# A change to a kernel

A Trainium2 kernel in raw Bass. Each change is traced through the code before it is run; then its result is given, and at the end why.

## The inputs

From the reference program:

~~~python
kernel_name = 'mk_decoder_preln_d1_seqx_r8_eb07d1'
~~~

The reference program's inputs, by name, type and shape:

~~~text
x: float32 [4, 256, 256]
ctx_2048: float32 [4, 512, 256]
mask_1xSxS2_ff0: float32 [1, 256, 512]
L0_attn_W_DKV: float32 [256, 64]
L0_attn_b_DKV: float32 [64]
L0_attn_W_UK: float32 [64, 256]
L0_attn_b_UK: float32 [256]
L0_attn_W_UV: float32 [64, 256]
L0_attn_b_UV: float32 [256]
L0_attn_W_DQ: float32 [256, 64]
L0_attn_b_DQ: float32 [64]
L0_attn_W_UQ: float32 [64, 256]
L0_attn_b_UQ: float32 [256]
L0_attn_W_QR: float32 [64, 64]
L0_attn_b_QR: float32 [64]
L0_attn_W_KR: float32 [256, 64]
L0_attn_b_KR: float32 [64]
L0_xattn_Wq: float32 [256, 2048]
L0_xattn_bq: float32 [2048]
L0_xattn_Wk: float32 [256, 512]
L0_xattn_bk: float32 [512]
L0_xattn_Wv: float32 [256, 512]
L0_xattn_bv: float32 [512]
L0_xattn_Wo: float32 [2048, 256]
L0_xattn_qn_w: float32 [128]
L0_xattn_kn_w: float32 [128]
L0_ffn_gate_w: float32 [15, 256]
L0_ffn_w1: float32 [15, 176, 256]
L0_ffn_w2: float32 [15, 256, 176]
L0_ffn_w3: float32 [15, 176, 256]
L0_ffn_sw1: float32 [176, 256]
L0_ffn_sw2: float32 [256, 176]
L0_ffn_sw3: float32 [176, 256]
~~~

## The kernel

This version passes the check below. Parts that the changes do not touch are left out, as marked.

~~~python
from contextlib import ExitStack
import numpy as np
import concourse.bass as bass
from concourse import mybir
F32 = mybir.dt.float32
F32R = mybir.dt.float32r
ALU = mybir.AluOpType
ACT = mybir.ActivationFunctionType
X = mybir.AxisListType.X
P = 128
B, T, D = 4, 256, 256
NT = B * T // P
TB = T // P
C = D // P
LN_EPS = 1e-5
NH, DC = 16, 64
DH, DR = D // NH, DC // NH
DQ = DH + DR
HW = 64
KS = 3 * DQ
KM = KS + 2
VW = 32
NP = NH // 2
SA_SCALE = float(DQ) ** -0.5
SE, XH, KV, HD = 512, 16, 4, 128
KT_ = SE // P
GR = XH // KV
GW = GR * HD
RMS_EPS = 1e-6
XSCALE = float(HD) ** -0.5
NE, INTER = 15, 176
IH = INTER // 2
EW = 16
XG = 4
NSLOT = (2 * B * T - NE) // P + NE
FINITE_LOW = -3.0e38
def xattn_tasks():
    tasks = {}
    def put(slot, *task):
        tasks.setdefault(slot, []).append(task)
# ... lines 41 to 66 left out
EVACUATED = ("CT", "XT", "KP", "VP", "QP", "KT", "QT")
def layer(nc, x, ctx_in, mask, W_DKV, b_DKV, W_UK, b_UK, W_UV, b_UV, W_DQ, b_DQ, W_UQ, b_UQ, W_QR, b_QR,
          W_KR, b_KR, Wq, bq, Wk, bk, Wv, bv, Wo, qn_w, kn_w, gate_wT, w13T, w2T, rope_cs, out):
    es = ExitStack()
    with es:
        def sb(name, shape, dt=F32, stack=es):
            return stack.enter_context(nc.sbuf_tensor(name, shape, dt))
        def sem(name):
            return es.enter_context(nc.semaphore(name))
        ps = [es.enter_context(nc.psum_tensor(f"bank{i}", [P, 512], F32)) for i in range(8)]
        xs = sb("xs", [P, NT, D])
        ident = sb("ident", [P, P])
        OFF_K, OFF_V, OFF_Q, W_COLS = 0, C * KV * HD, 2 * C * KV * HD, 2 * C * KV * HD + C * XH * HD
        Wkvq = [sb(f"Wkvq{i}", [P, W_COLS], F32R) for i in "hl"]
        bias_hl = sb("bias_hl", [98, 2, 512], F32R)
        ones2 = sb("ones2", [98, P], F32R)
        stats = sb("stats", [P, 2, 6])
# ... lines 84 to 86 left out
        lnv = sb("lnv", [P, 16])
        r0 = sb("r0", [P, 16])
        nwt = sb("nwt", [P, 16])
        rln = sb("rln", [P, NT])
        upper = sb("upper", [P, P])
        onesf = sb("onesf", [P, P])
        iota_e = sb("iota_e", [P, EW])
        iota_t = sb("iota_t", [P, NT])
        iota_j = sb("iota_j", [P, 32])
        esA = ExitStack()
        es.enter_context(esA)
        w1 = sb("w1", [P, C, 192], F32, esA)
        w2kv = sb("w2kv", [DC, 2 * D], F32, esA)
        w2q = sb("w2q", [P, D + DC], F32, esA)
        b1 = sb("b1", [P, 192], F32, esA)
        b2 = sb("b2", [P, 832], F32, esA)
        cs = sb("cs", [P, TB, 2, 4], F32, esA)
        xn = sb("xn", [P, 2, D], F32, esA)
        xnT = sb("xnT", [P, 2, C, P], F32, esA)
        c1 = sb("c1", [P, 2, 128], F32, esA)
        rr = sb("rr", [P, 3, 2, DC], F32, esA)
        cT = sb("cT", [P, 2, P], F32, esA)
        cat = sb("cat", [P, 2, 2, NH, DQ], F32, esA)
        rp1 = sb("rp1", [P, 2 * NH, DR], F32, esA)
        rp2 = sb("rp2", [P, 2 * NH, DR], F32, esA)
        qks = sb("qks", [P, 2, 2, NH, HW], F32R, esA)
        wraw = sb("wraw", [P, 2, 512], F32, esA)
        braw = sb("braw", [6, 512], F32, esA)
        bsp = [sb(f"bsp{i}", [6, 512], F32R, esA) for i in "hl"]
        qkw = sb("qkw", [P, 2], F32, esA)
        zeros = sb("zeros", [P, D], F32, esA)
        qkT = sb("qkT", [P, 2, NP, B * T], F32R, esA)
        va = sb("va", [P, NT, NH, VW], F32, esA)
        oTs = sb("oTs", [P, 2, 2 * T], F32, esA)
        mneg = sb("mneg", [P, 2, TB, NH], F32, esA)
        msp = sb("msp", [P, TB, 2, 2, NP], F32R, esA)
        mT = sb("mT", [32, 2, T], F32R, esA)
# ... lines 124 to 170 left out
        before = sb("before", [P, NT + 1, EW], F32, esF)
# ... lines 172 to 185 left out
        hT = sb("hT", [IH, 2, 2, P], F32, esF)
        ys = sb("ys", [P, 2, D], F32, esF)
        yg = [sb(f"yg{i}", [P, NT, D], F32, esF) for i in range(2)]
        esF.close()
        xg_dram = nc.dram_tensor("rows_by_slot", (NSLOT * P, D), F32, kind="Internal").ap()
        yg_dram = nc.dram_tensor("results_by_slot", (NSLOT * P, D), F32, kind="Internal").ap()
        ld_small, ld_b, ld_mask, ld_ctx, st_out, mrow = [
            sem(n) for n in ("ld_small", "ld_b", "ld_mask", "ld_ctx", "st_out", "mrow_moved")]
        act_self, dve_self, pool_self = sem("act_self"), sem("dve_self"), sem("pool_self")
        consts = sem("consts_ready")
        w_read, w_split, b_split, qkw_read = sem("w_chunk_read"), sem("w_split"), sem("b_split"), sem("qkw_read")
        var_ready, r0_ready, rln_ready = sem("var_ready"), sem("r0_ready"), sem("rln_ready")
        xn_ready, xnT_ps, xnT_ready, c_ps, c_ready, cT_ps, cT_ready, kvq_ps, cat_ready = [
            sem(n) for n in ("xn_ready", "xnT_ps", "xnT_ready", "c_ps", "c_ready", "cT_ps", "cT_ready",
                             "kvq_ps", "cat_ready")]
        kvq_read = sem("kvq_read")
        hi_ready, lo_ready, qk_ps, qkA, qkD = [sem(n) for n in ("hi_ready", "lo_ready", "qk_ps", "qk_by_act", "qk_by_dve")]
        s1_ps, s1_max, m_hi, m_lo, mT_ps, mT_ready = [
            sem(n) for n in ("s1_ps", "s1_max", "m_hi", "m_lo", "mT_ps", "mT_ready")]
        sT_ps, pTs_ready, o_ps, oTs_ready, o_rows, x1_ready = [
            sem(n) for n in ("sT_ps", "pTs_ready", "o_ps", "oTs_ready", "o_rows", "x1_ready")]
        ld_x = [sem(f"ld_x{i}") for i in range(2)]
        m_ps, ctx_hi, ctx_lo, xT_hi, xT_lo = [sem(n) for n in ("m_ps", "ctx_hi", "ctx_lo", "xT_hi", "xT_lo")]
        bias_placed, wo_high, wo_split, w_high = [sem(n) for n in ("bias_placed", "wo_high", "wo_split", "w_high")]
# ... lines 210 to 217 left out
        ld_e, zeroed, zero_src = [sem(n) for n in ("ld_experts", "xg_zeroed", "zero_src")]
# ... lines 219 to 238 left out
        def stage_slots():
            return range(NT + 4)
        TURN_BANKS = (5, 6, 7, 2)
        M_LAG, P2_LAG, PV_LAG, TURN_LAG = 17, 24, 2, 3
        UNITS = B * NH
        side = {}
        tasks = xattn_tasks()
        FIRST, LAST = min(tasks), 8 * B * KV + 7
# ... lines 247 to 259 left out
        def released(task):
            kind, *a = task
            if kind in ("KP", "QP"):
                return raw_ready, norm_unit[(kind[0], *a)] + 1
            return {"CT": lambda b, c: (ctx_lo, C * b + c + 1), "XT": lambda b: (xT_lo, b + 1),
                    "VP": lambda b, kt: (v_ready, KT_ * b + kt + 1), "KT": lambda n: (kT_lo, n + 1),
                    "QT": lambda n, qt: (qT_lo, TB * n + qt + 1)}[kind](*a)
        def products_of(s):
            return [t for t in tasks.get(s - 1, ()) if t[0] in EVACUATED]
        def other_work(s):
            return [t for t in tasks.get(s, ()) if t[0] not in EVACUATED]
        def side_bank(task):
            return ps[6 + side[task] % 2]
        block = es.enter_context(nc.Block())
        @block.sync
        def _(sp):
            sp.dma_start(xs[:, 0:TB, :], x_dram[:, 0:TB, :]).then_inc(ld_x[0], 16)
            sp.dma_start(xs[:, TB:NT, :], x_dram[:, TB:NT, :]).then_inc(ld_x[1], 16)
            w1_parts = ((0, W_DKV), (DC, W_DQ), (2 * DC, W_KR))
            for off, w in w1_parts:
                sp.dma_start(w1[:, :, off:off + DC], w.rearrange("(c p) n -> p c n", p=P)).then_inc(ld_small, 16)
            for off, v, n in ((0, b_DKV, DC), (DC, b_DQ, DC), (2 * DC, b_KR, DC)):
                sp.dma_start(b1[:, off:off + n], v.rearrange("(a n) -> a n", a=1).to_broadcast([P, n])).then_inc(ld_small, 16)
            sp.dma_start(w2kv[:, 0:D], W_UK).then_inc(ld_small, 16)
            sp.dma_start(w2kv[:, D:2 * D], W_UV).then_inc(ld_small, 16)
            sp.dma_start(w2q[DC:P, 0:D], W_UQ).then_inc(ld_small, 16)
            sp.dma_start(w2q[DC:P, D:D + DC], W_QR).then_inc(ld_small, 16)
            for off, v, n in ((0, b_UK, D), (D, b_UV, D), (2 * D, b_UQ, D), (3 * D, b_QR, DC)):
                sp.dma_start(b2[:, off:off + n], v.rearrange("(a n) -> a n", a=1).to_broadcast([P, n])).then_inc(ld_small, 16)
            sp.dma_start(cs[:], rope_cs).then_inc(ld_small, 16)
            for row, v in ((0, bq), (4, bk), (5, bv)):
                sp.dma_start(braw[row:row + v.shape[0] // 512, :], v.rearrange("(a n) -> a n", n=512)).then_inc(ld_b, 16)
            sp.dma_start(qkw[:, 0:1], qn_w.rearrange("(p a) -> p a", a=1)).then_inc(ld_b, 16)
            sp.dma_start(qkw[:, 1:2], kn_w.rearrange("(p a) -> p a", a=1)).then_inc(ld_b, 16)
            for i, (off, src) in enumerate(chunks):
                if i >= 2:
                    sp.wait_ge(w_split, i - 1)
                if i == 2:
                    sp.wait_ge(b_split, 3)
                    for j in range(6):
                        for part in range(2):
                            row = 32 * (j % 4) + part
                            sp.dma_start(bias_hl[row:row + 1, j // 4, :].bitcast(F32), bsp[part][j:j + 1, :].bitcast(F32)).then_inc(bias_placed, 16)
                sp.dma_start(wraw[:, i % 2, :], src).then_inc(ld_w[i % 2], 16)
            sp.wait_ge(zero_src, 1)
            sp.dma_start(xg_dram.rearrange("(j p) d -> p j d", p=P),
                         zeros[:].unsqueeze(1).to_broadcast([P, NSLOT, D])).then_inc(zeroed, 16)
            sp.wait_ge(s1_ps, 1)
            sp.wait_ge(w_split, len(chunks))
            sp.wait_ge(bias_placed, 16 * 12)
            sp.wait_ge(zeroed, 16)
            for i in range(2):
                sp.dma_start(wraw2[:, i, :].rearrange("p (h n) -> p h n", h=2), wo_chunks[i]).then_inc(ld_wo[i], 16)
            sp.dma_start(craw[:], ctx_in[0].rearrange("(k p) d -> p k d", p=P)).then_inc(ld_ctx, 16)
            sp.dma_start(msk[:], mask.rearrange("a (j p) e -> p (a j) e", p=P)).then_inc(ld_mask, 16)
            for b in range(B):
                if b:
                    sp.wait_ge(mrow, 64 * b)
                sp.wait_ge(mT_ready, b + 1)
                for jj in range(2):
                    for part in range(2):
                        row = jj * 16 + part * 8
                        to = 64 * jj + KS + part
                        sp.dma_start(qkT[to:to + 1, 0, :, b * T:(b + 1) * T].bitcast(F32), mT[row:row + 8, b % 2, :].bitcast(F32)).then_inc(mrow, 16)
            for b in range(1, B):
                sp.wait_ge(m_ps, side[("CT", b - 1, 1)] + 1)
                sp.dma_start(craw[:], ctx_in[b].rearrange("(k p) d -> p k d", p=P)).then_inc(ld_ctx, 16)
            sp.wait_ge(x2_ready, B)
            sp.dma_start(gw[:, :, 0:NE], gate_wT.rearrange("(c p) e -> p c e", p=P)).then_inc(ld_shared, 16)
            sp.dma_start(w13[:, NE, :, :], w13T[NE].rearrange("(c p) n -> p c n", p=P)).then_inc(ld_shared, 16)
            sp.dma_start(w2s[:, NE, :, :], w2T[NE].rearrange("(c p) n -> p c n", p=IH)).then_inc(ld_shared, 16)
            for e in range(0, NE, 5):
                sp.dma_start(w13[:, e:e + 5].rearrange("p e c n -> p (e c) n"),
                             w13T[e:e + 5].rearrange("e (c p) n -> p (e c) n", p=P)).then_inc(ld_e, 16)
                sp.dma_start(w2s[:, e:e + 5].rearrange("p e c n -> p (e c) n"),
                             w2T[e:e + 5].rearrange("e (c p) n -> p (e c) n", p=IH)).then_inc(ld_e, 16)
            xg_rows = xg_dram.rearrange("(j p) d -> p j d", p=P)
            yg_rows = yg_dram.rearrange("(j p) d -> p j d", p=P)
            def load(j, buf):
                sp.dma_start(xg[:, buf:buf + 1, :], xg_rows[:, bass.ds(j, 1), :]).then_inc(xg_ld[buf], 16)
            def store(j, par):
                sp.wait_ge(y_read, j + NT + 1)
                sp.dma_start(yg_rows[:, bass.ds(j, 1), :], ys[:, par:par + 1, :]).then_inc(y_st[par], 16)
# ... lines 343 to 355 left out
            for t in range(NT):
                sp.wait_ge(done, t + 1)
                sp.dma_start(out_dram[:, t, :], xs[:, t, :]).then_inc(st_out, 16)
            sp.wait_ge(st_out, 16 * NT)
        @block.gpsimd
        def _(pool):
            n_self = 0
            def link(ins):
                nonlocal n_self
                n_self += 1
                ins.then_inc(pool_self, 1)
                pool.wait_ge(pool_self, n_self)
            link(pool.memset(ident[:], 0.0))
            link(pool.memset(qks[:].bitcast(F32), 0.0))
            link(pool.memset(va[:], 0.0))
            pool.memset(va[:, :, :, DH:DH + 1], 1.0).then_inc(consts, 1)
            pool.affine_select(out=ident[:], in_=ident[:], compare_op=ALU.not_equal, fill=1.0, base=0,
                               pattern=[[-1, P]], channel_multiplier=1).then_inc(consts, 1)
            pool.memset(qks[:, :, 1, :, KS:KM].bitcast(F32), 1.0).then_inc(consts, 1)
            pool.memset(ones2[:].bitcast(F32), 1.0).then_inc(consts, 1)
            pool.memset(zeros[:], 0.0).then_inc(zero_src, 1)
            pool.memset(onesf[:], 1.0).then_inc(pool_self, 1)
            link(pool.memset(upper[:], 1.0))
            n_self += 1
            pool.wait_ge(pool_self, n_self)
            pool.affine_select(out=upper[:], in_=upper[:], compare_op=ALU.is_gt, fill=0.0, base=0, pattern=[[1, P]],
                               channel_multiplier=-1).then_inc(consts, 1)
            pool.iota(iota_e[:], pattern=[[1, EW]], base=0, channel_multiplier=0,
                      allow_small_or_imprecise_dtypes=True).then_inc(consts, 1)
            pool.iota(iota_t[:], pattern=[[P, NT]], base=0, channel_multiplier=0,
                      allow_small_or_imprecise_dtypes=True).then_inc(consts, 1)
            pool.iota(iota_j[:], pattern=[[1, 32]], base=0, channel_multiplier=0,
                      allow_small_or_imprecise_dtypes=True).then_inc(consts, 1)
            pool.wait_ge(ld_b, 16 * 5)
            link(pool.tensor_tensor(wqk[:], qkw[:, 0:1], qkw[:, 1:2], ALU.mult))
            pool.tensor_scalar(wqk[:], wqk[:], XSCALE, None, ALU.mult).then_inc(b_split, 1)
            pool.tensor_copy(bsp[0][:], braw[:]).then_inc(b_split, 1)
            pool.wait_ge(b_split, 2)
            pool.tensor_tensor(bsp[1][:], braw[:], bsp[0][:].bitcast(F32), ALU.subtract).then_inc(b_split, 1)
            def split_weights(i):
                off, _ = chunks[i]
                pool.wait_ge(w_high, i + 1)
                pool.tensor_tensor(Wkvq[1][:, off:off + 512], wraw[:, i % 2, :], Wkvq[0][:, off:off + 512].bitcast(F32),
                                   ALU.subtract).then_inc(w_split, 1)
# ... lines 400 to 408 left out
            def square(u, raw):
                pool.wait_ge(raw_ready, u + 1)
                if u >= 2:
                    pool.wait_ge(ss_ready, u - 1)
                pool.tensor_tensor(sq[:, u % 2, :], raw, raw, ALU.mult).then_inc(sq_ready, 1)
# ... lines 414 to 417 left out
            for s in range(FIRST, LAST):
                for kind, *a in products_of(s) + other_work(s):
# ... lines 420 to 423 left out
                    if kind == "NW":
# ... lines 425 to 427 left out
                        v = raw[:].rearrange("p k (g d) -> p (k g) d", d=HD)
                        pool.tensor_tensor(v, v, r[:].unsqueeze(2).to_broadcast([P, 4 * tiles, HD]), ALU.mult).then_inc(normed, 1)
                    if kind == "VS":
                        n, = a
# ... lines 432 to 436 left out
                        pool.tensor_tensor(vS[1][:, n % 2], src, vS[0][:, n % 2].bitcast(F32), ALU.subtract).then_inc(v_split, 1)
            pool.wait_ge(zeroed, 16)
            pool.wait_ge(xn3_ready, NT)
            pool.wait_ge(slots_ready, 1)
# ... lines 441 to 444 left out
            for par in range(2):
                pool.wait_ge(y_st[par], 16 * (NSLOT // 2))
            for t in range(NT):
                for k in range(2):
# ... lines 449 to 452 left out
        def _(act):
            n_self = 0
            def link(ins):
                nonlocal n_self
                n_self += 1
                ins.then_inc(act_self, 1)
                act.wait_ge(act_self, n_self)
            def rsqrt_guess(n, ready, at, done):
                act.wait_ge(ready, at)
                link(nc.scalar.activation(lnv[:, 0:n], ve[:, 0:n], ACT.Ln))
                nc.scalar.activation(r0[:, 0:n], lnv[:, 0:n], ACT.Exp, scale=-0.5).then_inc(done, 1)
            act.preload_act_table_set("natural_log_exp_and_others")
            rsqrt_guess(TB, var_ready, 1, r0_ready)
            rsqrt_guess(NT - TB, var_ready, 2, r0_ready)
            for k in stage_slots():
                t = k - 2
                if 0 <= t < NT:
                    act.wait_ge(cT_ps, t + 1)
                    if t >= 2:
                        act.wait_ge(kvq_ps, t - 1)
# ... lines 473 to 480 left out
                if 0 <= t < NT:
# ... lines 482 to 487 left out
                    act.copy(dst[:, 0:NH, DQ:2 * DQ], src[:, 0:NH, :])
                    act.copy(dst[:, NH:2 * NH, 2 * DQ:KS], src[:, NH:2 * NH, :]).then_inc(hi_ready, 1)
                t = k - 4
                if 0 <= t < NT:
                    for g in range(2):
                        act.wait_ge(qk_ps, 4 * t + g + 1)
                        act.copy(qkT[:, 0, 4 * g:4 * g + 4, t * P:(t + 1) * P],
                                 ps[TURN_BANKS[g]][:].rearrange("p (a n) -> p a n", a=4)).then_inc(qkA, 1)
                off, _ = chunks[k]
                act.wait_ge(ld_w[k % 2], 16 * (k // 2 + 1))
                act.copy(Wkvq[0][:, off:off + 512], wraw[:, k % 2, :]).then_inc(w_high, 1)
            for u in range(UNITS + P2_LAG + PV_LAG + 2):
                i = (u - P2_LAG) // 4
                if u % 4 == 0 and 0 <= i < len(wo_chunks):
                    if 1 <= i < len(wo_chunks) - 1:
                        act.wait_ge(wo_split, i)
                        act.dma_start(wraw2[:, (i + 1) % 2, :].rearrange("p (h n) -> p h n", h=2),
                                      wo_chunks[i + 1]).then_inc(ld_wo[(i + 1) % 2], 16)
# ... lines 506 to 508 left out
                b = (u - M_LAG + 1) // NH
                if u >= M_LAG - 1 and (u - M_LAG + 1) % NH == 0 and b < B:
                    act.wait_ge(s1_max, NH * (b + 1))
                    if b:
# ... lines 513 to 515 left out
                    if b >= 2:
                        act.wait_ge(mrow, 64 * (b - 1))
                    act.copy(mT[:, b % 2, :], ps[(17 * b + 16) % 2][0:32, 0:T]).then_inc(mT_ready, 1)
                v = u - P2_LAG
# ... lines 520 to 532 left out
            for s in range(FIRST, LAST):
# ... lines 534 to 586 left out
                if 0 <= s < 8 * B * KV:
                    act.wait_ge(S_masked, s + 1)
                    nc.scalar.activation(pb[:, s % 3, :], pb[:, s % 3, :], ACT.Exp, bias=nmax[:, s % 3:s % 3 + 1], scale=-1.0,
                                         accum_out=psm[:, s % 3:s % 3 + 1]).then_inc(exp_done, 1)
                for kind, *a in other_work(s):
                    if kind == "LNV":
                        rsqrt_guess(TB, var_ready, 3 + a[0], r0_ready)
                    if kind == "VE":
                        n = norm_chain[tuple(a)]
                        rsqrt_guess(16 if a[0] == "K" else 8, rk_var, n + 1, rk_r0)
            rsqrt_guess(NT, var_ready, 3 + B, r0_ready)
            for u in range(4):
                act.wait_ge(x3_ps, u + 1)
                act.copy(xn3T[:, u // 2, (u % 2) * 512:(u % 2 + 1) * 512], ps[u][:]).then_inc(x3_T, 1)
            act.wait_ge(lgm_ready, 1)
            nc.scalar.activation(lge[:], lg[:], ACT.Exp).then_inc(lge_ready, 1)
            def silu(i, par):
                act.wait_ge(up_ps, i + 1)
                nc.scalar.activation(sg[:, par, :], ps[2 + par][:, 0:INTER], ACT.Silu).then_inc(sg_ready, 1)
            def turn_rows(j, par):
                act.wait_ge(xg_ps, j + 1)
                act.copy(xgT[:, par].rearrange("p c n -> p (c n)"), ps[par][:, 0:D]).then_inc(xgT_ready, 1)
# ... lines 609 to 616 left out
            with act.Fori(0, NSLOT // 2 - 1) as k:
                for par in range(2):
# ... lines 619 to 621 left out
                    turn_rows(j + 1, par)
            act.wait_ge(hh_ready, NT + NSLOT - 2)
            silu(NT + NSLOT - 1, 1)
        @block.vector
        def _(dve):
            n_self = 0
            def link(ins):
                nonlocal n_self
                n_self += 1
                ins.then_inc(dve_self, 1)
                dve.wait_ge(dve_self, n_self)
            def polish(n, ready, at, r, done):
                dve.wait_ge(ready, at)
                link(dve.tensor_tensor(nwt[:, 0:n], r0[:, 0:n], r0[:, 0:n], ALU.mult))
                link(dve.tensor_tensor(nwt[:, 0:n], nwt[:, 0:n], ve[:, 0:n], ALU.mult))
                link(dve.tensor_scalar(nwt[:, 0:n], nwt[:, 0:n], -0.5, 1.5, ALU.mult, ALU.add))
                dve.tensor_tensor(r, r0[:, 0:n], nwt[:, 0:n], ALU.mult).then_inc(done, 1)
            def row_stats(tiles):
                for i, t in enumerate(tiles):
                    link(dve.bn_stats(stats[:, t % 2, :], xs[:, t, :]))
                    link(dve.bn_aggr(mv[:, t, :], stats[:, t % 2, :]))
                dve.tensor_scalar(ve[:, 0:len(tiles)], mv[:, tiles[0]:tiles[-1] + 1, 1], LN_EPS, None, ALU.add).then_inc(var_ready, 1)
            dve.wait_ge(ld_x[0], 16)
            row_stats(range(TB))
            polish(TB, r0_ready, 1, rln[:, 0:TB], rln_ready)
            dve.wait_ge(ld_x[1], 16)
            row_stats(range(TB, NT))
            polish(NT - TB, r0_ready, 2, rln[:, TB:NT], rln_ready)
            dve.wait_ge(rln_ready, 2)
            for k in stage_slots():
                t = k
                if 0 <= t < NT:
                    if t >= 2:
                        dve.wait_ge(xnT_ps, t - 1)
                    dve.tensor_scalar(xn[:, t % 2, :], xs[:, t, :], mv[:, t, 0:1], rln[:, t:t + 1], ALU.subtract,
                                      ALU.mult).then_inc(xn_ready, 1)
                t = k - 3
                if 0 <= t < NT:
                    dve.wait_ge(kvq_ps, t + 1)
                    if t >= 2:
                        dve.wait_ge(lo_ready, 2 * (t - 1))
                        dve.wait_ge(hi_ready, t - 1)
                    def heads(a):
                        return a.rearrange("p (h d) -> p h d", h=NH)
                    dve.tensor_tensor(cat[:, t % 2, 1, :, 0:DH], heads(ps[3][:, 0:D]), heads(b2[:, 0:D]), ALU.add)
                    if t == 0:
                        dve.wait_ge(consts, 1)
                    dve.tensor_tensor(va[:, t, :, 0:DH], heads(ps[3][:, D:2 * D]), heads(b2[:, D:2 * D]), ALU.add)
                    dve.tensor_tensor(cat[:, t % 2, 0, :, 0:DH], heads(ps[4][:, 0:D]), heads(b2[:, 2 * D:3 * D]), ALU.add)
                    dve.tensor_tensor(rr[:, t % 3, 0, :], ps[4][:, D:D + DC], b2[:, 3 * D:3 * D + DC],
                                      ALU.add).then_inc(kvq_read, 1)
                    dve.wait_ge(kvq_read, t + 1)
                    dve.wait_ge(c_ready, t + 1)
                    rin = rr[:, t % 3].rearrange("p a (h d) -> p (a h) d", d=DR)
                    cos4 = cs[:, t % TB, 0:1, :].to_broadcast([P, 2 * NH, DR])
                    sin4 = cs[:, t % TB, 1:2, :].to_broadcast([P, 2 * NH, DR])
                    dve.tensor_tensor(rp1[:], rin, cos4, ALU.mult)
                    link(dve.tensor_tensor(rp2[:], rin, sin4, ALU.mult))
                    co = cat[:, t % 2].rearrange("p a h d -> p (a h) d")
                    dve.tensor_tensor(co[:, :, DH:DH + 2], rp1[:, :, 0:DR:2], rp1[:, :, 1:DR:2], ALU.subtract)
                    dve.tensor_tensor(co[:, :, DH + 2:DQ], rp2[:, :, 0:DR:2], rp2[:, :, 1:DR:2], ALU.add).then_inc(cat_ready, 1)
                t = k - 1
                if 0 <= t < NT:
                    if t == 0:
                        dve.wait_ge(ld_small, 16 * 15)
                    dve.wait_ge(c_ps, t + 1)
                    if t >= 2:
                        dve.wait_ge(cT_ps, t - 1)
                    dve.tensor_tensor(rr[:, t % 3, 1, :], ps[1][:, 128:192], b1[:, 128:192], ALU.add)
                    dve.tensor_tensor(c1[:, t % 2, :], ps[1][:, 0:128], b1[:, 0:128], ALU.add).then_inc(c_ready, 1)
                t = k - 4
                if 0 <= t < NT:
                    for g in range(2, 4):
                        dve.wait_ge(qk_ps, 4 * t + g + 1)
                        dve.tensor_copy(qkT[:, 1, 4 * (g - 2):4 * (g - 2) + 4, t * P:(t + 1) * P],
                                        ps[TURN_BANKS[g]][:].rearrange("p (a n) -> p a n", a=4)).then_inc(qkD, 1)
            for u in range(UNITS + P2_LAG + PV_LAG + TURN_LAG + 1):
                if u < UNITS:
                    b, h = u // NH, u % NH
                    dve.wait_ge(s1_ps, u + 1)
                    if h == 0 and b >= 2:
                        dve.wait_ge(m_lo, b - 1)
                    dve.tensor_reduce(mneg[:, b % 2, :, h:h + 1], ps[(17 * b + h) % 2][:].rearrange("p (q k) -> p q k", q=TB),
                                      X, ALU.max, negate=True).then_inc(s1_max, 1)
                b = (u - M_LAG + 1) // NH
                if u >= M_LAG - 1 and (u - M_LAG + 1) % NH == 0 and b < B:
                    dve.wait_ge(m_hi, b + 1)
                    dve.tensor_tensor(msp[:, :, :, 1, :], mneg[:, b % 2].rearrange("p q (a j) -> p q j a", j=2),
# ... lines 710 to 721 left out
            dve.wait_ge(w_split, len(chunks))
            dve.wait_ge(bias_placed, 16 * 12)
            for s in range(FIRST, LAST):
                if s >= 5 and s % 2 == 1 and (s - 5) // 2 < B * XH:
# ... lines 726 to 728 left out
                if 0 <= s < 8 * B * KV:
                    dve.wait_ge(S_ps, s + 1)
                    if s == 0:
                        dve.wait_ge(ld_mask, 16)
                    if s >= 3:
                        dve.wait_ge(pT_ps, s - 2)
# ... lines 735 to 766 left out
                if 0 <= s - 2 < 8 * B * KV:
# ... lines 768 to 770 left out
                    dve.tensor_tensor(pT[1][:, (i // 2) % 2, :, cols], ps[2 + i % 2][:].rearrange("p (k n) -> p k n", k=KT_),
                                      pT[0][:, (i // 2) % 2, :, cols].bitcast(F32), ALU.subtract).then_inc(pT_lo, 1)
                if s >= 6 and s % 2 == 0 and (s - 6) // 2 < B * XH and ((s - 6) // 2) % XH == XH - 1:
                    h = (s - 6) // 2
                    b = h // XH
                    dve.wait_ge(wo_ps, h + 1)
                    dve.tensor_tensor(xs[:, TB * b:TB * b + TB, :], ps[5][:].rearrange("p (q d) -> p q d", q=TB),
                                      xs[:, TB * b:TB * b + TB, :], ALU.add).then_inc(x2_ready, 1)
                for kind, *a in other_work(s):
                    if kind == "LNV":
                        row_stats(range(TB * a[0], TB * a[0] + TB))
                    if kind == "LNW":
                        b, = a
                        polish(TB, r0_ready, 3 + b, rln[:, TB * b:TB * b + TB], rln_ready)
                        dve.wait_ge(rln_ready, 3 + b)
                        if b:
                            dve.wait_ge(m_ps, side[("XT", b - 1)] + 1)
                        for q in range(TB):
                            t = TB * b + q
                            dve.tensor_scalar(xnD[:, q, :], xs[:, t, :], mv[:, t, 0:1], rln[:, t:t + 1], ALU.subtract,
                                              ALU.mult).then_inc(xnD_ready, 1)
                    if kind == "SS":
# ... lines 793 to 803 left out
                    if kind == "NW":
                        n = norm_chain[tuple(a)]
                        r = rK if a[0] == "K" else rQ
                        polish(16 if a[0] == "K" else 8, rk_r0, n + 1, r[:], rk_ready)
            dve.wait_ge(x2_ready, B)
            row_stats(range(NT))
            polish(NT, r0_ready, 3 + B, rln[:], rln_ready)
            dve.wait_ge(rln_ready, 3 + B)
            for t in range(NT):
                dve.tensor_scalar(xn3[:, t, :], xs[:, t, :], mv[:, t, 0:1], rln[:, t:t + 1], ALU.subtract,
                                  ALU.mult).then_inc(xn3_ready, 1)
            def by_row(a):
                return a.unsqueeze(2).to_broadcast([P, NT, EW])
            experts = iota_e[:].unsqueeze(1).to_broadcast([P, NT, EW])
            def pick(k):
                link(dve.tensor_reduce(top[k][:], lg[:], X, ALU.max))
                link(dve.tensor_tensor(eq[:], lg[:], by_row(top[k][:]), ALU.is_equal))
                link(dve.scalar_tensor_tensor(eq[:], eq[:], -float(EW), experts, ALU.mult, ALU.add))
                link(dve.tensor_reduce(first_e[:], eq[:], X, ALU.min))
                link(dve.tensor_tensor(oh[k][:], eq[:], by_row(first_e[:]), ALU.is_equal))
            dve.wait_ge(consts, 8)
            link(dve.memset(lg[:, :, NE:EW], FINITE_LOW))
            dve.wait_ge(gate_ps, 1)
# ... lines 827 to 867 left out
            def product(i, par):
                dve.wait_ge(sg_ready, i + 1)
                dve.tensor_tensor(hh[:, par, :], ps[2 + par][:, INTER:2 * INTER], sg[:, par, :], ALU.mult).then_inc(hh_ready, 1)
            def turn_hidden(i, par):
                dve.wait_ge(h_ps, i + 1)
                dve.tensor_copy(hT[:, par].rearrange("p c n -> p (c n)"), ps[4 + par][0:IH, 0:2 * P]).then_inc(hT_ready, 1)
            def add_shared(t):
                dve.wait_ge(y_ps, t + 1)
                dve.tensor_tensor(xs[:, t, :], ps[6 + t % 2][:, 0:D], xs[:, t, :], ALU.add).then_inc(y_read, 1)
            def keep_result(j, par, stored):
                if stored is not None:
                    dve.wait_ge(y_st[par], stored)
                dve.wait_ge(y_ps, j + NT + 1)
                dve.tensor_copy(ys[:, par, :], ps[6 + par][:, 0:D]).then_inc(y_read, 1)
# ... lines 882 to 888 left out
            def two_tiles(k, stored):
                for par in range(2):
                    j = 2 * k + par + 1
                    dve.wait_ge(h_ps, j + (NT - 1))
                    product(j + NT, 1 - par)
                    keep_result(j - 1, par, stored)
                    turn_hidden(j + NT, 1 - par)
# ... lines 896 to 910 left out
        def _(pe):
            def split_product(o, lhs, rhs, first, last):
                for i, (a, b) in enumerate(((0, 0), (0, 1), (1, 0))):
                    ins = pe.matmul(o, lhs[a], rhs[b], start=first and i == 0, stop=last and i == 2, skip_group_check=True)
                return ins
            def add_bias(bank, j):
                rows = slice(32 * (j % 4), 32 * (j % 4) + 2)
                return pe.matmul(bank[:], ones2[rows, :], bias_hl[rows, j // 4, :], start=False, stop=True, skip_group_check=True)
            pe.wait_ge(consts, 4)
            for k in stage_slots():
                t = k - 3
                if 0 <= t < NT:
                    pe.wait_ge(cT_ready, t + 1)
                    if t:
                        pe.wait_ge(kvq_read, t)
                    pe.matmul(ps[3][:], cT[0:DC, t % 2, :], w2kv[:], start=True, stop=True)
                    pe.matmul(ps[4][:, 0:D + DC], cT[DC:P, t % 2, :], w2q[DC:P, :], start=True, stop=True).then_inc(kvq_ps, 1)
                t = k - 1
                if 0 <= t < NT:
                    pe.wait_ge(xnT_ready, t + 1)
                    if t == 0:
                        pe.wait_ge(ld_small, 16 * 15)
                    if t:
                        pe.wait_ge(c_ready, t)
                    for c in range(C):
                        ins = pe.matmul(ps[1][:, 0:192], xnT[:, t % 2, c, :], w1[:, c, :], start=c == 0, stop=c == C - 1)
                    ins.then_inc(c_ps, 1)
                t = k
                if 0 <= t < NT:
# ... lines 940 to 942 left out
                    for c in range(C):
                        ins = pe.transpose(ps[0][:, c * P:(c + 1) * P], xn[:, t % 2, c * P:(c + 1) * P], ident[:])
                    ins.then_inc(xnT_ps, 1)
                t = k - 2
                if 0 <= t < NT:
                    pe.wait_ge(c_ready, t + 1)
                    if t:
                        pe.wait_ge(cT_ready, t)
                    pe.transpose(ps[0][:, D:D + P], c1[:, t % 2, :], ident[:]).then_inc(cT_ps, 1)
                t = k - 4
                if 0 <= t < NT:
# ... lines 954 to 964 left out
            for u in range(UNITS + P2_LAG + PV_LAG + TURN_LAG):
# ... lines 966 to 986 left out
                if 0 <= v < UNITS:
                    b, h = v // NH, v % NH
                    lo = HW * (h % 2)
                    if h == 0:
                        pe.wait_ge(mrow, 64 * (b + 1))
                    if v >= 2:
                        pe.wait_ge(pTs_ready, v - 1)
# ... lines 994 to 1022 left out
            pe.wait_ge(w_split, len(chunks))
            pe.wait_ge(bias_placed, 16 * 12)
            STEPS = 8 * B * KV
            for s in range(FIRST, LAST):
# ... lines 1027 to 1065 left out
                for task in tasks.get(s, ()):
# ... lines 1067 to 1073 left out
                    if kind == "CT":
                        b, c = a
                        pe.wait_ge(ld_ctx, 16 * (b + 1))
                        for kt in range(KT_):
                            ins = pe.transpose(bank[:, kt * P:(kt + 1) * P], craw[:, kt, c * P:(c + 1) * P], ident[:])
# ... lines 1079 to 1127 left out
            def up(i, par, lhs, e):
                for c in range(C):
                    ins = pe.matmul(ps[2 + par][:, 0:2 * INTER], lhs[c], w13[:, e, c, :], start=c == 0, stop=c == C - 1)
                ins.then_inc(up_ps, 1)
            def turn_hidden(i, par):
                pe.wait_ge(hh_ready, i + 1)
                for c in range(2):
                    ins = pe.transpose(ps[4 + par][0:IH, c * P:(c + 1) * P], hh[:, par, c * IH:(c + 1) * IH], ident[:])
                ins.then_inc(h_ps, 1)
            def down(i, par, e):
                pe.wait_ge(hT_ready, i + 1)
                for c in range(2):
                    ins = pe.matmul(ps[6 + par][:, 0:D], hT[:, par, c, :], w2s[:, e, c, :], start=c == 0, stop=c == 1)
                ins.then_inc(y_ps, 1)
            def turn_rows(j, par, buf, ld):
                pe.wait_ge(xg_ld[buf], ld)
                for c in range(C):
                    ins = pe.transpose(ps[par][:, c * P:(c + 1) * P], xg[:, buf, c * P:(c + 1) * P], ident[:])
                ins.then_inc(xg_ps, 1)
# ... lines 1147 to 1161 left out
            def experts_of(k):
                word = pe.value_load(expi[0:1, bass.ds(k, 1)], min_val=0, max_val=EW ** (XG + 1) - 1)
                return [word // EW ** i % EW for i in range(XG + 1)]
# ... lines 1165 to 1198 left out
_INS = ["x", "ctx_2048", "mask_1xSxS2_ff0"] + ["L0_attn_" + n for n in (
    "W_DKV", "b_DKV", "W_UK", "b_UK", "W_UV", "b_UV", "W_DQ", "b_DQ", "W_UQ", "b_UQ", "W_QR", "b_QR", "W_KR", "b_KR")] + [
    "L0_xattn_" + n for n in ("Wq", "bq", "Wk", "bk", "Wv", "bv", "Wo", "qn_w", "kn_w")]
def rope_table():
    f32 = np.float32
    freqs = f32(10000.0) ** (-(np.arange(0, DR, 2, dtype=f32) / f32(DR)))
    theta = np.arange(T, dtype=f32)[:, None] * freqs[None, :]
    cos, sin = np.cos(theta), np.sin(theta)
    rows = np.stack([np.stack([cos, sin], -1).reshape(T, DR), np.stack([sin, cos], -1).reshape(T, DR)], 1)
    return np.ascontiguousarray(rows.reshape(TB, P, 2, DR).transpose(1, 0, 2, 3).astype(f32))
def kernel(**inputs):
# ... lines 1210 to 1213 left out
    def give(name, a):
        arrays[name] = a
        args.append(nc.dram_tensor(name, a.shape, mybir.dt.from_np(a.dtype), kind="ExternalInput").ap())
# ... lines 1217 to 1220 left out
    w1, w3, w2 = (np.concatenate([f[n], f["s" + n][None]]) for n in ("w1", "w3", "w2"))
# ... lines 1222 to 1224 left out
    args.append(nc.dram_tensor("out_0", (B, T, D), F32, kind="ExternalOutput").ap())
# ... lines 1226 to 1229 left out
~~~

## The check

Each version is built for the chip and then run in the instruction-level simulator with its race detector on. The run must end, and the outputs must be finite and agree with the reference within bounds. A version can fail by a data race, a semaphore race, a deadlock, NaN or inf, wrong values, a read of memory that it has not written, or a refusal by the build. The simulator fills memory that was never written with NaN and refuses most reads of bytes that still belong to an earlier tile.

## Change 1, to the kernel above

~~~diff
--- before.py
+++ after.py
@@ -11,6 +11,7 @@
 B, T, D = 4, 256, 256
 NT = B * T // P
 TB = T // P
+LN1_SETS = NT // TB
 C = D // P
 LN_EPS = 1e-5
 NH, DC = 16, 64
@@ -90,6 +91,7 @@
         rln = sb("rln", [P, NT])
         upper = sb("upper", [P, P])
         onesf = sb("onesf", [P, P])
+        zeros = sb("zeros", [P, D])
         iota_e = sb("iota_e", [P, EW])
         iota_t = sb("iota_t", [P, NT])
         iota_j = sb("iota_j", [P, 32])
@@ -114,7 +116,6 @@
         braw = sb("braw", [6, 512], F32, esA)
         bsp = [sb(f"bsp{i}", [6, 512], F32R, esA) for i in "hl"]
         qkw = sb("qkw", [P, 2], F32, esA)
-        zeros = sb("zeros", [P, D], F32, esA)
         qkT = sb("qkT", [P, 2, NP, B * T], F32R, esA)
         va = sb("va", [P, NT, NH, VW], F32, esA)
         oTs = sb("oTs", [P, 2, 2 * T], F32, esA)
@@ -189,8 +190,8 @@
         esF.close()
         xg_dram = nc.dram_tensor("rows_by_slot", (NSLOT * P, D), F32, kind="Internal").ap()
         yg_dram = nc.dram_tensor("results_by_slot", (NSLOT * P, D), F32, kind="Internal").ap()
-        ld_small, ld_b, ld_mask, ld_ctx, st_out, mrow = [
-            sem(n) for n in ("ld_small", "ld_b", "ld_mask", "ld_ctx", "st_out", "mrow_moved")]
+        ld_small, ld_down, ld_b, ld_mask, ld_ctx, st_out, mrow = [
+            sem(n) for n in ("ld_small", "ld_down", "ld_b", "ld_mask", "ld_ctx", "st_out", "mrow_moved")]
         act_self, dve_self, pool_self = sem("act_self"), sem("dve_self"), sem("pool_self")
         consts = sem("consts_ready")
         w_read, w_split, b_split, qkw_read = sem("w_chunk_read"), sem("w_split"), sem("b_split"), sem("qkw_read")
@@ -274,19 +275,11 @@
         @block.sync
         def _(sp):
             sp.dma_start(xs[:, 0:TB, :], x_dram[:, 0:TB, :]).then_inc(ld_x[0], 16)
+            for off, w in ((0, W_DKV), (DC, W_DQ), (2 * DC, W_KR)):
+                sp.dma_start(w1[:, :, off:off + DC], w.rearrange("(c p) n -> p c n", p=P)).then_inc(ld_down, 16)
+            for off, v, n in ((0, b_DKV, DC), (DC, b_DQ, DC), (2 * DC, b_KR, DC)):
+                sp.dma_start(b1[:, off:off + n], v.rearrange("(a n) -> a n", a=1).to_broadcast([P, n])).then_inc(ld_down, 16)
             sp.dma_start(xs[:, TB:NT, :], x_dram[:, TB:NT, :]).then_inc(ld_x[1], 16)
-            w1_parts = ((0, W_DKV), (DC, W_DQ), (2 * DC, W_KR))
-            for off, w in w1_parts:
-                sp.dma_start(w1[:, :, off:off + DC], w.rearrange("(c p) n -> p c n", p=P)).then_inc(ld_small, 16)
-            for off, v, n in ((0, b_DKV, DC), (DC, b_DQ, DC), (2 * DC, b_KR, DC)):
-                sp.dma_start(b1[:, off:off + n], v.rearrange("(a n) -> a n", a=1).to_broadcast([P, n])).then_inc(ld_small, 16)
-            sp.dma_start(w2kv[:, 0:D], W_UK).then_inc(ld_small, 16)
-            sp.dma_start(w2kv[:, D:2 * D], W_UV).then_inc(ld_small, 16)
-            sp.dma_start(w2q[DC:P, 0:D], W_UQ).then_inc(ld_small, 16)
-            sp.dma_start(w2q[DC:P, D:D + DC], W_QR).then_inc(ld_small, 16)
-            for off, v, n in ((0, b_UK, D), (D, b_UV, D), (2 * D, b_UQ, D), (3 * D, b_QR, DC)):
-                sp.dma_start(b2[:, off:off + n], v.rearrange("(a n) -> a n", a=1).to_broadcast([P, n])).then_inc(ld_small, 16)
-            sp.dma_start(cs[:], rope_cs).then_inc(ld_small, 16)
             for row, v in ((0, bq), (4, bk), (5, bv)):
                 sp.dma_start(braw[row:row + v.shape[0] // 512, :], v.rearrange("(a n) -> a n", n=512)).then_inc(ld_b, 16)
             sp.dma_start(qkw[:, 0:1], qn_w.rearrange("(p a) -> p a", a=1)).then_inc(ld_b, 16)
@@ -294,20 +287,15 @@
             for i, (off, src) in enumerate(chunks):
                 if i >= 2:
                     sp.wait_ge(w_split, i - 1)
-                if i == 2:
-                    sp.wait_ge(b_split, 3)
-                    for j in range(6):
-                        for part in range(2):
-                            row = 32 * (j % 4) + part
-                            sp.dma_start(bias_hl[row:row + 1, j // 4, :].bitcast(F32), bsp[part][j:j + 1, :].bitcast(F32)).then_inc(bias_placed, 16)
                 sp.dma_start(wraw[:, i % 2, :], src).then_inc(ld_w[i % 2], 16)
-            sp.wait_ge(zero_src, 1)
-            sp.dma_start(xg_dram.rearrange("(j p) d -> p j d", p=P),
-                         zeros[:].unsqueeze(1).to_broadcast([P, NSLOT, D])).then_inc(zeroed, 16)
+                sp.wait_ge(b_split, 3)
+                for j in range(6):
+                    for part in range(2):
+                        row = 32 * (j % 4) + part
+                        sp.dma_start(bias_hl[row:row + 1, j // 4, :].bitcast(F32), bsp[part][j:j + 1, :].bitcast(F32)).then_inc(bias_placed, 16)
             sp.wait_ge(s1_ps, 1)
             sp.wait_ge(w_split, len(chunks))
             sp.wait_ge(bias_placed, 16 * 12)
-            sp.wait_ge(zeroed, 16)
             for i in range(2):
                 sp.dma_start(wraw2[:, i, :].rearrange("p (h n) -> p h n", h=2), wo_chunks[i]).then_inc(ld_wo[i], 16)
             sp.dma_start(craw[:], ctx_in[0].rearrange("(k p) d -> p k d", p=P)).then_inc(ld_ctx, 16)
@@ -324,6 +312,10 @@
             for b in range(1, B):
                 sp.wait_ge(m_ps, side[("CT", b - 1, 1)] + 1)
                 sp.dma_start(craw[:], ctx_in[b].rearrange("(k p) d -> p k d", p=P)).then_inc(ld_ctx, 16)
+                if b == 1:
+                    sp.wait_ge(zero_src, 1)
+                    sp.dma_start(xg_dram.rearrange("(j p) d -> p j d", p=P),
+                                 zeros[:].unsqueeze(1).to_broadcast([P, NSLOT, D])).then_inc(zeroed, 16)
             sp.wait_ge(x2_ready, B)
             sp.dma_start(gw[:, :, 0:NE], gate_wT.rearrange("(c p) e -> p c e", p=P)).then_inc(ld_shared, 16)
             sp.dma_start(w13[:, NE, :, :], w13T[NE].rearrange("(c p) n -> p c n", p=P)).then_inc(ld_shared, 16)
@@ -366,12 +358,12 @@
                 ins.then_inc(pool_self, 1)
                 pool.wait_ge(pool_self, n_self)
             link(pool.memset(ident[:], 0.0))
+            pool.affine_select(out=ident[:], in_=ident[:], compare_op=ALU.not_equal, fill=1.0, base=0,
+                               pattern=[[-1, P]], channel_multiplier=1).then_inc(consts, 1)
             link(pool.memset(qks[:].bitcast(F32), 0.0))
+            pool.memset(qks[:, :, 1, :, KS:KM].bitcast(F32), 1.0).then_inc(consts, 1)
             link(pool.memset(va[:], 0.0))
             pool.memset(va[:, :, :, DH:DH + 1], 1.0).then_inc(consts, 1)
-            pool.affine_select(out=ident[:], in_=ident[:], compare_op=ALU.not_equal, fill=1.0, base=0,
-                               pattern=[[-1, P]], channel_multiplier=1).then_inc(consts, 1)
-            pool.memset(qks[:, :, 1, :, KS:KM].bitcast(F32), 1.0).then_inc(consts, 1)
             pool.memset(ones2[:].bitcast(F32), 1.0).then_inc(consts, 1)
             pool.memset(zeros[:], 0.0).then_inc(zero_src, 1)
             pool.memset(onesf[:], 1.0).then_inc(pool_self, 1)
@@ -462,8 +454,14 @@
                 link(nc.scalar.activation(lnv[:, 0:n], ve[:, 0:n], ACT.Ln))
                 nc.scalar.activation(r0[:, 0:n], lnv[:, 0:n], ACT.Exp, scale=-0.5).then_inc(done, 1)
             act.preload_act_table_set("natural_log_exp_and_others")
+            act.dma_start(w2kv[:, 0:D], W_UK).then_inc(ld_small, 16)
+            act.dma_start(w2kv[:, D:2 * D], W_UV).then_inc(ld_small, 16)
+            act.dma_start(w2q[DC:P, 0:D], W_UQ).then_inc(ld_small, 16)
+            act.dma_start(w2q[DC:P, D:D + DC], W_QR).then_inc(ld_small, 16)
+            for off, v, n in ((0, b_UK, D), (D, b_UV, D), (2 * D, b_UQ, D), (3 * D, b_QR, DC)):
+                act.dma_start(b2[:, off:off + n], v.rearrange("(a n) -> a n", a=1).to_broadcast([P, n])).then_inc(ld_small, 16)
+            act.dma_start(cs[:], rope_cs).then_inc(ld_small, 16)
             rsqrt_guess(TB, var_ready, 1, r0_ready)
-            rsqrt_guess(NT - TB, var_ready, 2, r0_ready)
             for k in stage_slots():
                 t = k - 2
                 if 0 <= t < NT:
@@ -496,6 +494,8 @@
                 off, _ = chunks[k]
                 act.wait_ge(ld_w[k % 2], 16 * (k // 2 + 1))
                 act.copy(Wkvq[0][:, off:off + 512], wraw[:, k % 2, :]).then_inc(w_high, 1)
+                if k % TB == 0 and k // TB + 1 < LN1_SETS:
+                    rsqrt_guess(TB, var_ready, k // TB + 2, r0_ready)
             for u in range(UNITS + P2_LAG + PV_LAG + 2):
                 i = (u - P2_LAG) // 4
                 if u % 4 == 0 and 0 <= i < len(wo_chunks):
@@ -590,11 +590,11 @@
                                          accum_out=psm[:, s % 3:s % 3 + 1]).then_inc(exp_done, 1)
                 for kind, *a in other_work(s):
                     if kind == "LNV":
-                        rsqrt_guess(TB, var_ready, 3 + a[0], r0_ready)
+                        rsqrt_guess(TB, var_ready, LN1_SETS + 1 + a[0], r0_ready)
                     if kind == "VE":
                         n = norm_chain[tuple(a)]
                         rsqrt_guess(16 if a[0] == "K" else 8, rk_var, n + 1, rk_r0)
-            rsqrt_guess(NT, var_ready, 3 + B, r0_ready)
+            rsqrt_guess(NT, var_ready, LN1_SETS + 1 + B, r0_ready)
             for u in range(4):
                 act.wait_ge(x3_ps, u + 1)
                 act.copy(xn3T[:, u // 2, (u % 2) * 512:(u % 2 + 1) * 512], ps[u][:]).then_inc(x3_T, 1)
@@ -644,13 +644,10 @@
             dve.wait_ge(ld_x[0], 16)
             row_stats(range(TB))
             polish(TB, r0_ready, 1, rln[:, 0:TB], rln_ready)
-            dve.wait_ge(ld_x[1], 16)
-            row_stats(range(TB, NT))
-            polish(NT - TB, r0_ready, 2, rln[:, TB:NT], rln_ready)
-            dve.wait_ge(rln_ready, 2)
             for k in stage_slots():
                 t = k
                 if 0 <= t < NT:
+                    dve.wait_ge(rln_ready, t // TB + 1)
                     if t >= 2:
                         dve.wait_ge(xnT_ps, t - 1)
                     dve.tensor_scalar(xn[:, t % 2, :], xs[:, t, :], mv[:, t, 0:1], rln[:, t:t + 1], ALU.subtract,
@@ -665,7 +662,8 @@
                         return a.rearrange("p (h d) -> p h d", h=NH)
                     dve.tensor_tensor(cat[:, t % 2, 1, :, 0:DH], heads(ps[3][:, 0:D]), heads(b2[:, 0:D]), ALU.add)
                     if t == 0:
-                        dve.wait_ge(consts, 1)
+                        dve.wait_ge(consts, 4)
+                        dve.wait_ge(ld_small, 16 * 9)
                     dve.tensor_tensor(va[:, t, :, 0:DH], heads(ps[3][:, D:2 * D]), heads(b2[:, D:2 * D]), ALU.add)
                     dve.tensor_tensor(cat[:, t % 2, 0, :, 0:DH], heads(ps[4][:, 0:D]), heads(b2[:, 2 * D:3 * D]), ALU.add)
                     dve.tensor_tensor(rr[:, t % 3, 0, :], ps[4][:, D:D + DC], b2[:, 3 * D:3 * D + DC],
@@ -683,7 +681,7 @@
                 t = k - 1
                 if 0 <= t < NT:
                     if t == 0:
-                        dve.wait_ge(ld_small, 16 * 15)
+                        dve.wait_ge(ld_down, 16 * 6)
                     dve.wait_ge(c_ps, t + 1)
                     if t >= 2:
                         dve.wait_ge(cT_ps, t - 1)
@@ -695,6 +693,12 @@
                         dve.wait_ge(qk_ps, 4 * t + g + 1)
                         dve.tensor_copy(qkT[:, 1, 4 * (g - 2):4 * (g - 2) + 4, t * P:(t + 1) * P],
                                         ps[TURN_BANKS[g]][:].rearrange("p (a n) -> p a n", a=4)).then_inc(qkD, 1)
+                if k % TB == 0 and k // TB + 1 < LN1_SETS:
+                    if k == 0:
+                        dve.wait_ge(ld_x[1], 16)
+                    first = k + TB
+                    row_stats(range(first, first + TB))
+                    polish(TB, r0_ready, k // TB + 2, rln[:, first:first + TB], rln_ready)
             for u in range(UNITS + P2_LAG + PV_LAG + TURN_LAG + 1):
                 if u < UNITS:
                     b, h = u // NH, u % NH
@@ -781,8 +785,8 @@
                         row_stats(range(TB * a[0], TB * a[0] + TB))
                     if kind == "LNW":
                         b, = a
-                        polish(TB, r0_ready, 3 + b, rln[:, TB * b:TB * b + TB], rln_ready)
-                        dve.wait_ge(rln_ready, 3 + b)
+                        polish(TB, r0_ready, LN1_SETS + 1 + b, rln[:, TB * b:TB * b + TB], rln_ready)
+                        dve.wait_ge(rln_ready, LN1_SETS + 1 + b)
                         if b:
                             dve.wait_ge(m_ps, side[("XT", b - 1)] + 1)
                         for q in range(TB):
@@ -807,8 +811,8 @@
                         polish(16 if a[0] == "K" else 8, rk_r0, n + 1, r[:], rk_ready)
             dve.wait_ge(x2_ready, B)
             row_stats(range(NT))
-            polish(NT, r0_ready, 3 + B, rln[:], rln_ready)
-            dve.wait_ge(rln_ready, 3 + B)
+            polish(NT, r0_ready, LN1_SETS + 1 + B, rln[:], rln_ready)
+            dve.wait_ge(rln_ready, LN1_SETS + 1 + B)
             for t in range(NT):
                 dve.tensor_scalar(xn3[:, t, :], xs[:, t, :], mv[:, t, 0:1], rln[:, t:t + 1], ALU.subtract,
                                   ALU.mult).then_inc(xn3_ready, 1)
@@ -916,11 +920,14 @@
             def add_bias(bank, j):
                 rows = slice(32 * (j % 4), 32 * (j % 4) + 2)
                 return pe.matmul(bank[:], ones2[rows, :], bias_hl[rows, j // 4, :], start=False, stop=True, skip_group_check=True)
-            pe.wait_ge(consts, 4)
+            pe.wait_ge(consts, 1)
             for k in stage_slots():
                 t = k - 3
                 if 0 <= t < NT:
                     pe.wait_ge(cT_ready, t + 1)
+                    if t == 0:
+                        pe.wait_ge(ld_small, 16 * 9)
+                        pe.wait_ge(consts, 4)
                     if t:
                         pe.wait_ge(kvq_read, t)
                     pe.matmul(ps[3][:], cT[0:DC, t % 2, :], w2kv[:], start=True, stop=True)
@@ -929,7 +936,7 @@
                 if 0 <= t < NT:
                     pe.wait_ge(xnT_ready, t + 1)
                     if t == 0:
-                        pe.wait_ge(ld_small, 16 * 15)
+                        pe.wait_ge(ld_down, 16 * 3)
                     if t:
                         pe.wait_ge(c_ready, t)
                     for c in range(C):
~~~

### Trace

1. The diff in order.
   - `LN1_SETS = NT // TB` = 8 // 2 = 4.
   - `zeros` moves from stack `esA` to `es`.
   - A new semaphore `ld_down` appears.
   - SP: the `w1` and `b1` loads go onto `ld_down`. The `w2kv`, `w2q`, `b2` and `cs` loads leave SP.
   - SP chunk loop: the `if i == 2` guard goes, and the `bias_hl` copies now follow the `wraw` load.
   - SP: the zero fill of `xg_dram` moves into the `ctx_in` loop at `b == 1`, and SP's wait on `zeroed` goes.
   - Pool: the `consts` producers are reordered.
   - ACT: nine loads on `ld_small`; LayerNorm guesses are spread over slots.
   - DVE: statistics are spread over slots; wait numbers for `consts`, `ld_small`, `ld_down`, `r0_ready` and `rln_ready` change.
   - PE: `consts` 1 then 4, `ld_small` 16*9, `ld_down` 16*3.

2. `zeros` is [128, 256] F32, 1 KiB per partition, and moves outside the region that is later reused. The fill is issued after `zero_src` reaches 1. The bytes now stay alive, so delaying the DMA does not expose them to a phase-two tensor. Pool still waits `zeroed` 16 before routing. Growth is 1 KiB at most in the other phases; the total cannot be formed from the printed lines. Closed.

3. Statistics counters. Before the loop `var_ready` is 1. At k = 0, 2, 4 the condition `k // TB + 1 < 4` holds, so DVE raises it to 2, 3, 4 for tiles 2-3, 4-5, 6-7. ACT waits for 2, 3, 4 at the same k. At k = 6, 6 // 2 + 1 = 4 is refused on both sides. The later `LNV` for b waits 5 + b and the final one waits 9, matching 4 + 4 + 1. `rln_ready` follows the same numbers. Tile t = 2 at k = 2 needs `rln_ready` 2, produced at k = 0.

4. Can the shared `ve` and `r0` be overwritten early? DVE rewrites `ve` only after `polish` of the previous set waited for `r0_ready`, so ACT has read it. DVE's own last read of `ve` is linked. ACT rewrites `r0` only after the next `var_ready`, which DVE raises after linked statistics behind the last `polish` instruction. No cycle is seen: ACT at k = 0 needs `ld_w[0]`, whose load SP issues before its new `b_split` wait.

5. Pool constants. Increment 1 is `ident`, 2 the `qks` ones, 3 the `va` ones, 4 `ones2`. PE needs `ident` first, at `consts` 1. The linked `qks` memset lies between increments 1 and 2, and each core goes through the instructions in order. DVE writes `va` after `consts` 4, which covers the zeros and the ones. The `qks` users follow `cat_ready`, whose first increment is behind that wait, as far as printed lines show.

6. `ld_small`: two `w2kv`, two `w2q`, four `b2`, one `cs` = 9, total 144. On DVE the first `cat` addition reads `b2` above `dve.wait_ge(ld_small, 16 * 9)`. Is that read early? It follows `kvq_ps` 1, and PE raised that only after its own `ld_small` 144 wait. That chain closes it.

7. `ld_down`: six DMAs, total 96. DVE waits 96, which means all. PE waits `16 * 3` = 48 before reading `w1`, while the three `b1` loads are issued right behind with no wait. The Trainium skill's DMA page says completion is not FIFO per issuing engine and that two DMAs in flight on one semaphore can fill each other's count. Increments of the `b1` loads can therefore meet 48 while part of a `w1` load has not landed. This is an exposed count, and an exposed read of `w1`; by the time PE arrives the loads have probably landed.

8. Bias placement. W_COLS = 2*1024 + 4096 = 6144, so about 12 chunks of 512. In the new text `sp.wait_ge(b_split, 3)` and the `for j in range(6)` block sit at the indentation of the `wraw` load, inside `for i, (off, src) in enumerate(chunks)`. With no guard they run for every i.
   - i = 0: `wraw[:,0]` load; `b_split` 3 arrives; 12 DMAs write rows 0,1,32,33,64,65,96,97 of `bias_hl`, each +16.
   - i = 1: no `w_split` wait, `b_split` is already 3; the same 12 destinations are written again at once. Nothing waits for the first 12.
   - i = 5: only `w_split` 4 is waited for, which says nothing of the `bias_hl` copies of i = 3 and i = 4.
   - i = 11: `w_split` 10, then the last 12. In all 144 DMAs, 2304 increments.

9. Is any order established between the trips? Between i = 0 and i = 1 SP passes only `b_split`, raised by Pool long before. The DMA page says that two DMAs through one engine or queue are not ordered in their writes and that the semaphore wait is the ordering available. So `bias_hl[0:1, 0, :]` is written by two unordered DMAs; identical contents do not order the accesses.

10. The readers. PE, DVE and SP wait `bias_placed` 16*12 = 192, reached by the first trips out of 2304. PE's `add_bias` reads `bias_hl` after `w_split` 12 and `bias_placed` 192; the i = 11 copies are issued after `w_split` 10 only, and neither count covers their completion. SP's `bias_placed` 192 likewise lets `wraw2` and `craw` loads start while copies may still read `bsp`, which is an `esA` tensor. Even with in-order completion on the SP queue, 192 would not cover the later trips.

11. Zero fill timing: SP reaches it after `m_ps` of `("CT", 0, 1)`, and `zero_src` was raised early by Pool, so nothing is blocked. The ACT loads need no space check; destinations, dtypes and issuing engine are legal for plain copies.

12. Weighing. Two faults stand. The `bias_hl` rewriting is independent of timing: the second trip always overlaps the first trip's bytes with no ordering wait. The `ld_down` 48 count, and the `bias_placed` 192 count, are semaphore races in kind and could be named instead if the checker meets PE's wait first. The unordered writes to `bias_hl` are present on every schedule. The expected first failure is a data race, with a semaphore race as the nearest alternative.

Verdict before the run: it fails with a data race (chance of passing: 4 in 100).

### Result

The version failed with a semaphore race.

~~~text
SemaphoreRace: PE (I-5185) waits for semaphore $101 ld_down >= 48, which can be met by SP (I-53) (incremented it to 16), SP (I-54) (incremented it to 32), SP (I-55) (incremented it to 48) and also by SP (I-56) (incremented it to 64), SP (I-57) (incremented it to 80), SP (I-58) (incremented it to 96): on hardware the wait may pass after either.
~~~

## Trying a fix

Step 7 found it: PE (I-5185) waits for `ld_down` 48, which SP's I-56 to I-58, the `b1` loads, can fill in place of `w1`'s I-53 to I-55. PE must count all six. Steps 8 to 10 found the unguarded `bias_hl` copies; one guarded trip mends them.

~~~diff
--- before.py
+++ after.py
@@ -289,9 +289,10 @@
                     sp.wait_ge(w_split, i - 1)
                 sp.dma_start(wraw[:, i % 2, :], src).then_inc(ld_w[i % 2], 16)
-                sp.wait_ge(b_split, 3)
-                for j in range(6):
-                    for part in range(2):
-                        row = 32 * (j % 4) + part
-                        sp.dma_start(bias_hl[row:row + 1, j // 4, :].bitcast(F32), bsp[part][j:j + 1, :].bitcast(F32)).then_inc(bias_placed, 16)
+                if i == 1:
+                    sp.wait_ge(b_split, 3)
+                    for j in range(6):
+                        for part in range(2):
+                            row = 32 * (j % 4) + part
+                            sp.dma_start(bias_hl[row:row + 1, j // 4, :].bitcast(F32), bsp[part][j:j + 1, :].bitcast(F32)).then_inc(bias_placed, 16)
             sp.wait_ge(s1_ps, 1)
             sp.wait_ge(w_split, len(chunks))
@@ -937,5 +938,5 @@
                     pe.wait_ge(xnT_ready, t + 1)
                     if t == 0:
-                        pe.wait_ge(ld_down, 16 * 3)
+                        pe.wait_ge(ld_down, 16 * 6)
                     if t:
                         pe.wait_ge(c_ready, t)
~~~

At 96 every increment of `ld_down` is counted, so no `b1` load can stand in for a `w1` load. With the guard there are 12 bias copies to disjoint rows, 192 increments, exactly what the readers wait for. The copies still follow the `wraw` load, and `b_split` 3 depends on no later SP work, so no cycle appears. The remaining risk is a fault in the spread LayerNorm slots or in left-out lines that the first message hid. Chance of passing: 88 in 100.

The patched version passed the check.

The run confirms that the check passes with both hunks; neither ran alone, and the patched version was not run on a chip. It cures the count. PE's first product now also waits for the `b1` loads; a semaphore of their own would avoid that. The forecast's "disjoint rows" is false: `32 * (j % 4) + part` gives eight rows for twelve copies, and `j // 4` keeps their slices apart.

## Why change 1 failed

The rule is in the Trainium skill's DMA page: a semaphore counts up to 16 independently finishing engines per DMA, completion is not FIFO per issuing engine, and a later DMA's early increments can fill an earlier one's count. The kernel before the change waited for `ld_small` at `16 * 15`, the full total of its fifteen loads, so no subset could satisfy it.

On a chip, PE could read part of `w1` before it lands, giving wrong products. The skill page reports stale data from the same pattern in one trn2 program. How often it would happen here was not run.

The trace in hindsight. Step 7 found the exact wait and mechanism, but softened it with "by the time PE arrives the loads have probably landed", a timing no line supports. Step 12 then ranked the `bias_hl` copies above it as "present on every schedule". Being present on every schedule does not make a fault the first one met: the six `ld_down` loads follow SP's first `xs` load, and PE meets the 48 at slot k = 1, before the `bias_placed` waits. The `bias_hl` copies also need `b_split` 3, which Pool raises only after `ld_b` 80 and its constants; the printed lines do not order the second trip's copies against PE's wait.

The second fault, in steps 8 to 10, is real in the code: the copies repeat on each trip, while the waits count the 192 of one trip. Step 12 assumed that the checker reports the repeated writes as a data race, first. No run shows this: the first run stopped at `ld_down`, and the patched version lacks the fault, because `if i == 1:` makes the twelve copies once.

To carry over. When loads are regrouped on a new semaphore, compare each wait with the sum of all increments that can be in flight at that point; a wait for a part of the group is a semaphore race, even if its DMAs were issued first, when an increment that it does not count is ordered neither after the wait nor after the increments that it counts.
